# A change to a kernel

A Trainium2 kernel in Tile for eight cores. Each change is traced through the code before it is run; then its result is given, and at the end why.

## The inputs

From the reference program:

~~~python
kernel_name = 'mk_xattn_ffn_d1_seqx_r4_d366f7'
~~~

The reference program's inputs, by name, type and shape, before any split over the cores:

~~~text
x: bfloat16 [2, 1024, 256]
ctx_1024: bfloat16 [2, 77, 256]
L0_xattn_ln_m_g: bfloat16 [256]
L0_xattn_ln_m_b: bfloat16 [256]
L0_xattn_ln_l_g: bfloat16 [256]
L0_xattn_ln_l_b: bfloat16 [256]
L0_xattn_Wq: bfloat16 [256, 1024]
L0_xattn_Wkv: bfloat16 [256, 2048]
L0_xattn_Wout: bfloat16 [1024, 256]
L0_ffn_group_centroids: bfloat16 [8, 256]
L0_ffn_expert_centroids: bfloat16 [32, 256]
L0_ffn_bias: bfloat16 [32]
L0_ffn_wg: bfloat16 [32, 256, 512]
L0_ffn_wu: bfloat16 [32, 256, 512]
L0_ffn_wd: bfloat16 [32, 512, 256]
L0_ffn_sg: bfloat16 [256, 512]
L0_ffn_su: bfloat16 [256, 512]
L0_ffn_sd: bfloat16 [512, 256]
~~~

## The kernel

This version passes the check below.

~~~python
from concourse import mybir
import concourse.bass as bass
from concourse.kernels.custom_comms.mesh import tile_mesh_allgather_device, tile_mesh_alltoall_device
BF = mybir.dt.bfloat16
F16 = mybir.dt.float16
F32 = mybir.dt.float32
I32 = mybir.dt.int32
U32 = mybir.dt.uint32
ALU = mybir.AluOpType
ACT = mybir.ActivationFunctionType
AX = mybir.AxisListType
RG = [list(range(8))]
EPS = 1e-5
ALL = ("core_a", "core_b", "hbm")
NK = 1101
CAP = 320
def input_shard_spec():
    return {
        "L0_xattn_Wq": (None, ALL),
        "L0_ffn_wg": (ALL, None, None),
        "L0_ffn_wu": (ALL, None, None),
        "L0_ffn_wd": (ALL, None, None),
    }
def kernel(tc, ins, outs):
    nc = tc.nc
    out = outs[0]
    x = ins["x"]
    ctx = ins["ctx_1024"]
    PSUM = bass.MemoryType.PSUM
    with (
        tc.sbuf_pool(name="cst", bufs=1) as cst,
        tc.sbuf_pool(name="big", bufs=1) as big,
        tc.sbuf_pool(name="wk", bufs=3) as wk,
        tc.sbuf_pool(name="sm", bufs=4) as sm,
        tc.tile_pool(name="dr", bufs=1, space=bass.MemoryType.DRAM) as dr,
        tc.tile_pool(name="psS", bufs=2, space=PSUM) as psS,
        tc.tile_pool(name="psO", bufs=1, space=PSUM) as psO,
        tc.tile_pool(name="psM", bufs=2, space=PSUM) as psM,
    ):
        xs = [[big.tile([128, 4, 256], BF, name=f"xs{b}{g}") for g in range(2)] for b in range(2)]
        xc = [big.tile([77, 256], BF, name=f"xc{b}") for b in range(2)]
        def load_x(eng, b, g):
            eng.dma_start(out=xs[b][g][:], in_=x[b, 512 * g:512 * g + 512, :].rearrange("(t p) f -> p t f", p=128))
        load_x(nc.sync, 0, 0)
        pid = nc.sync.partition_id()
        wq = big.tile([128, 2, 128], BF, name="wq")
        wk_ = big.tile([128, 2, 128], BF, name="wk_")
        wv = big.tile([128, 2, 128], BF, name="wv")
        wkv = ins["L0_xattn_Wkv"]
        gbb = cst.tile([128, 4, 2], BF, name="gbb")
        GB = ["ln_l_g", "ln_l_b", "ln_m_g", "ln_m_b"]
        for i in range(2):
            nc.scalar.dma_start(out=gbb[:, i, :], in_=ins["L0_xattn_" + GB[i]].rearrange("(c p) -> p c", p=128))
        nc.scalar.dma_start(out=wq[:], in_=ins["L0_xattn_Wq"].rearrange("(c p) f -> p c f", p=128))
        nc.sync.dma_start(out=wk_[:], in_=wkv[:, bass.ds(pid * 128, 128)].rearrange("(c p) f -> p c f", p=128))
        load_x(nc.scalar, 0, 1)
        nc.sync.dma_start(out=wv[:], in_=wkv[:, bass.ds(pid * 128 + 1024, 128)].rearrange("(c p) f -> p c f", p=128))
        nc.scalar.dma_start(out=xc[0][:], in_=ctx[0])
        for i in range(2, 4):
            nc.scalar.dma_start(out=gbb[:, i, :], in_=ins["L0_xattn_" + GB[i]].rearrange("(c p) -> p c", p=128))
        load_x(nc.sync, 1, 0)
        load_x(nc.sync, 1, 1)
        nc.sync.dma_start(out=xc[1][:], in_=ctx[1])
        xr = [big.tile([128, 256], BF, name=f"xr{b}") for b in range(2)]
        for b in range(2):
            nc.sync.dma_start(out=xr[b][:], in_=x[b, bass.ds(pid * 128, 128), :])
        cen = cst.tile([40, 256], BF, name="cen")
        nc.sync.dma_start(out=cen[0:8, :], in_=ins["L0_ffn_group_centroids"][:, :])
        nc.sync.dma_start(out=cen[8:40, :], in_=ins["L0_ffn_expert_centroids"][:, :])
        biasb = cst.tile([128, 32], BF, name="biasb")
        nc.sync.dma_start(out=biasb[:], in_=ins["L0_ffn_bias"][:].unsqueeze(0).to_broadcast([128, 32]))
        wo = big.tile([128, 8, 256], BF, name="wo")
        nc.sync.dma_start(out=wo[:], in_=ins["L0_xattn_Wout"].rearrange("(c p) f -> p c f", p=128))
        sg = big.tile([128, 2, 512], BF, name="sg")
        su = big.tile([128, 2, 512], BF, name="su")
        sd = big.tile([128, 4, 256], BF, name="sd")
        nc.sync.dma_start(out=sg[:], in_=ins["L0_ffn_sg"].rearrange("(c p) f -> p c f", p=128))
        nc.sync.dma_start(out=su[:], in_=ins["L0_ffn_su"].rearrange("(c p) f -> p c f", p=128))
        nc.sync.dma_start(out=sd[:], in_=ins["L0_ffn_sd"].rearrange("(c p) f -> p c f", p=128))
        wg = big.tile([128, 4, 2, 512], BF, name="wg")
        wu = big.tile([128, 4, 2, 512], BF, name="wu")
        wd = big.tile([128, 4, 4, 256], BF, name="wd")
        for e in range(4):
            nc.sync.dma_start(out=wg[:, e], in_=ins["L0_ffn_wg"][e].rearrange("(c p) f -> p c f", p=128))
            nc.sync.dma_start(out=wu[:, e], in_=ins["L0_ffn_wu"][e].rearrange("(c p) f -> p c f", p=128))
            nc.sync.dma_start(out=wd[:, e], in_=ins["L0_ffn_wd"][e].rearrange("(c p) f -> p c f", p=128))
        warm = cst.tile([128, 512], BF, name="warm")
        nc.vector.memset(warm[:], 1.0)
        ones_b = warm[:, 0:128]
        onesf = cst.tile([128, 128], F32, name="onesf")
        nc.gpsimd.memset(onesf[:], 1.0)
        nhalf = cst.tile([128, 16], F32, name="nhalf")
        nc.vector.memset(nhalf[:], -0.5)
        idb = cst.tile([128, 128], BF, name="idb")
        nc.gpsimd.affine_select(out=idb[:], in_=ones_b, compare_op=ALU.is_equal, fill=0.0, base=0, pattern=[[-1, 128]], channel_multiplier=1)
        idf = cst.tile([128, 128], F32, name="idf")
        nc.gpsimd.affine_select(out=idf[:], in_=onesf[:], compare_op=ALU.is_equal, fill=0.0, base=0, pattern=[[-1, 128]], channel_multiplier=1)
        ut = cst.tile([128, 128], BF, name="ut")
        nc.gpsimd.affine_select(out=ut[:], in_=ones_b, compare_op=ALU.is_gt, fill=0.0, base=0, pattern=[[1, 128]], channel_multiplier=-1)
        actw = cst.tile([128, 1], F32, name="actw")
        nc.scalar.activation(out=actw[:], in_=nhalf[:, 0:1], func=ACT.Exp)
        def warm_pe(n):
            pw = psS.tile([128, 2, 512], F32, name="ps")
            for i in range(n):
                nc.tensor.matmul(pw[:, 0, :], lhsT=warm[:, 0:128], rhs=warm[:], start=True, stop=True)
        tokf = cst.tile([128, 16], F32, name="tokf")
        iop = cst.tile([128, 128, 16], F16, name="iop")
        trash = cst.tile([128, 3], F32, name="trash")
        msk = cst.tile([128, 4, 16], F32, name="msk")
        val = cst.tile([128, 4, 16, 3], F32, name="val")
        part = dr.tile([2048 + 384, 256], BF, name="part")
        zt = big.tile([128, 2048], BF, name="zt")
        def moe_consts():
            nc.gpsimd.iota(tokf[:], [[128, 16]], base=0, channel_multiplier=1, allow_small_or_imprecise_dtypes=True)
            nc.gpsimd.iota(iop[:], [[1, 128], [0, 16]], base=0, channel_multiplier=0, allow_small_or_imprecise_dtypes=True)
            nc.gpsimd.iota(trash[:], [[128, 3]], base=2048, channel_multiplier=1, allow_small_or_imprecise_dtypes=True)
            nc.gpsimd.memset(msk[:], 1.0)
            nc.gpsimd.memset(msk[:, :, 0:1], 0.0)
            nc.gpsimd.memset(val[:], 1.0)
            for e in range(4):
                nc.gpsimd.tensor_copy(val[:, e, :, 0], tokf[:])
            nc.gpsimd.memset(zt[:], 0.0)
            for i in range(2):
                nc.sync.dma_start(out=part[i * 1024:(i + 1) * 1024, :].rearrange("(p a) f -> p (a f)", p=128), in_=zt[:])
            nc.sync.dma_start(out=part[2048:2432, :].rearrange("(p a) f -> p (a f)", p=128), in_=zt[:, 0:768])
        latT = [big.tile([128, 2, NK], BF, name=f"latT{b}") for b in range(2)]
        qT = [big.tile([128, 1024], BF, name=f"qT{b}") for b in range(2)]
        kT = [big.tile([128, NK], BF, name=f"kT{b}") for b in range(2)]
        vs = [big.tile([128, 9, 2, 65], BF, name=f"vs{b}") for b in range(2)]
        for b in range(2):
            nc.gpsimd.memset(vs[b][:, :, :, 64:65], 1.0)
        gb = cst.tile([128, 4, 2], F32, name="gb")
        nc.gpsimd.tensor_copy(gb[:, 0:2], gbb[:, 0:2])
        def stats(xsrc, nt, np_, c1, c0, tag):
            st = sm.tile([128, 2, 6], F32, name="st" + tag)
            mv = sm.tile([128, 2, 2], F32, name="mv" + tag)
            for t in range(nt):
                nc.vector.bn_stats(out=st[:np_, t], in_=xsrc(t))
            for t in range(nt):
                nc.vector.bn_aggr(out=mv[:np_, t], in_=st[:np_, t])
            vv = sm.tile([128, 2], F32, name="vv" + tag)
            nc.vector.tensor_scalar(out=vv[:np_, :nt], in0=mv[:np_, :nt, 1], scalar1=c1, scalar2=c0, op0=ALU.mult, op1=ALU.add)
            rs = sm.tile([128, 2], F32, name="rs" + tag)
            nc.gpsimd.tensor_tensor(out=rs[:np_, :nt], in0=vv[:np_, :nt], in1=nhalf[:np_, :nt], op=ALU.pow)
            return mv, rs
        def zed(b, g, sr, t):
            z = wk.tile([128, 256], BF, name="z", bufs=6)
            mv, rs = sr[t // 2]
            nc.vector.tensor_scalar(out=z[:], in0=xs[b][g][:, t, :], scalar1=mv[:, t % 2, 0:1], scalar2=rs[:, t % 2:t % 2 + 1], op0=ALU.subtract, op1=ALU.mult)
            return z
        def flip(pt, z, t, np_=128):
            for h in range(2):
                nc.tensor.transpose(pt[:, h, t * 128:t * 128 + np_], z[:np_, h * 128:(h + 1) * 128], idb[:np_, :np_])
        def lat_dve(b, pt, t0, n, h, i0=0):
            nc.vector.tensor_scalar(out=latT[b][:, h, t0:t0 + n], in0=pt[:, h, 0:n], scalar1=gb[:, i0, h:h + 1], scalar2=gb[:, i0 + 1, h:h + 1], op0=ALU.mult, op1=ALU.add)
        def lat_act(b, pt, t0, n, h, i0=0):
            nc.scalar.activation(out=latT[b][:, h, t0:t0 + n], in_=pt[:, h, 0:n], func=ACT.Identity, scale=gb[:, i0, h:h + 1], bias=gb[:, i0 + 1, h:h + 1])
        def proj(b, w, t0, n):
            pp = psM.tile([128, 512], F32, name="pm", tag="pm")
            for h in range(2):
                nc.tensor.matmul(pp[:, 0:n], lhsT=w[:, h, :], rhs=latT[b][:, h, t0:t0 + n], start=(h == 0), stop=(h == 1))
            return pp
        def vproj(b, g):
            pv = psM.tile([128, 4, 128], F32, name="pm", tag="pm")
            for t in range(4):
                for h in range(2):
                    nc.tensor.matmul(pv[:, t, :], lhsT=latT[b][:, h, g * 512 + t * 128:g * 512 + (t + 1) * 128], rhs=wv[:, h, :], start=(h == 0), stop=(h == 1))
            nc.vector.tensor_copy(vs[b][:, g * 4:g * 4 + 4, :, 0:64], pv[:].rearrange("p t (h d) -> p t h d", h=2))
        def stats2(b, g, t2):
            return stats(lambda t: xs[b][g][:, 2 * t2 + t, :], 2, 128, 1.0 + EPS, EPS * EPS, f"x{b}{g}")
        def statsc(b):
            return stats(lambda t: xc[b][:], 1, 77, 1.0, EPS, f"c{b}")
        def ctx_z(b, s):
            z = wk.tile([128, 256], BF, name="z", bufs=6)
            nc.vector.tensor_scalar(out=z[:77], in0=xc[b][:], scalar1=s[0][:77, 0, 0:1], scalar2=s[1][:77, 0:1], op0=ALU.subtract, op1=ALU.mult)
            return z
        def ctx_lat(b, z):
            pt = psM.tile([128, 2, 512], BF, name="pm", tag="pm")
            flip(pt, z, 0, 77)
            for h in range(2):
                lat_dve(b, pt, 1024, 77, h, 2)
        def ctx_kv(b):
            pp = proj(b, wk_, 1024, 77)
            nc.vector.tensor_copy(kT[b][:, 1024:NK], pp[:, 0:77])
            pv = psM.tile([128, 4, 128], F32, name="pm", tag="pm")
            for h in range(2):
                nc.tensor.matmul(pv[:77, 0, :], lhsT=latT[b][:, h, 1024:NK], rhs=wv[:, h, :], start=(h == 0), stop=(h == 1))
            nc.vector.tensor_copy(vs[b][:77, 8, :, 0:64], pv[:77, 0, :].rearrange("p (h d) -> p h d", h=2))
        def lead():
            sr = [stats2(0, 0, 0), stats2(0, 0, 1)]
            pt = [psM.tile([128, 2, 256], BF, name="pm", tag="pm") for _ in range(2)]
            for t in range(4):
                flip(pt[t // 2], zed(0, 0, sr, t), t % 2)
                if t % 2:
                    lat_dve(0, pt[t // 2], 256 * (t // 2), 256, 0)
                    lat_act(0, pt[t // 2], 256 * (t // 2), 256, 1)
            pk = proj(0, wk_, 0, 512)
            pq = proj(0, wq, 0, 512)
            nc.vector.tensor_copy(kT[0][:, 0:512], pk[:])
            nc.scalar.copy(out=qT[0][:, 0:512], in_=pq[:])
        def rest0():
            sr = [stats2(0, 1, 0), stats2(0, 1, 1)]
            zs = [zed(0, 1, sr, t) for t in range(4)]
            yield
            pt = psM.tile([128, 2, 512], BF, name="pm", tag="pm")
            for t in range(4):
                flip(pt, zs[t], t)
            for h in range(2):
                lat_dve(0, pt, 512, 512, h)
            yield
            pk = proj(0, wk_, 512, 512)
            nc.vector.tensor_copy(kT[0][:, 512:1024], pk[:])
            vproj(0, 0)
            yield
            nc.gpsimd.tensor_copy(gb[:, 2:4], gbb[:, 2:4])
            zc = ctx_z(0, statsc(0))
            vproj(0, 1)
            yield
            pq = proj(0, wq, 512, 512)
            nc.vector.tensor_copy(qT[0][:, 512:1024], pq[:])
            ctx_lat(0, zc)
            yield
            ctx_kv(0)
            yield
        def prep1():
            sr = [[], []]
            for g in range(2):
                for t2 in range(2):
                    sr[g].append(stats2(1, g, t2))
                    yield
            sc = statsc(1)
            yield
            for g in range(2):
                zs = [zed(1, g, sr[g], t) for t in range(4)]
                yield
                pt = psM.tile([128, 2, 512], BF, name="pm", tag="pm")
                for t in range(4):
                    flip(pt, zs[t], t)
                for h in range(2):
                    lat_dve(1, pt, 512 * g, 512, h)
                yield
                pk = proj(1, wk_, 512 * g, 512)
                nc.vector.tensor_copy(kT[1][:, 512 * g:512 * g + 512], pk[:])
                yield
                pq = proj(1, wq, 512 * g, 512)
                nc.vector.tensor_copy(qT[1][:, 512 * g:512 * g + 512], pq[:])
                yield
                vproj(1, g)
                yield
            zc = ctx_z(1, sc)
            yield
            ctx_lat(1, zc)
            yield
            ctx_kv(1)
            yield
        oT = [big.tile([128, 1024], BF, name=f"oT{b}") for b in range(2)]
        pes = {}
        pos = {}
        ons = {}
        def score(i):
            blk, c = divmod(i, 9)
            b, qb = divmod(blk, 2)
            nk = 128 if c < 8 else 77
            ps = psS.tile([128, 2, 512], F32, name="ps")
            for h in range(2):
                nc.tensor.matmul(ps[:nk, h, :], lhsT=kT[b][64 * h:64 * h + 64, c * 128:c * 128 + nk], rhs=qT[b][64 * h:64 * h + 64, qb * 512:(qb + 1) * 512], start=True, stop=True)
            pe = wk.tile([128, 2, 512], BF, name="pe", bufs=4)
            nc.scalar.activation(out=pe[:nk], in_=ps[:nk], func=ACT.Exp, scale=0.125)
            pes[i] = pe
        def mix(i):
            blk, c = divmod(i, 9)
            b, qb = divmod(blk, 2)
            nk = 128 if c < 8 else 77
            if c == 0:
                pos[blk] = [psO.tile([128, 4, 65], F32, name=f"po{h}") for h in range(2)]
            po = pos[blk]
            pe = pes.pop(i)
            for h in range(2):
                for q in range(4):
                    nc.tensor.matmul(po[h][:, q, :], lhsT=pe[:nk, h, q * 128:(q + 1) * 128], rhs=vs[b][:nk, c, h, :], start=(c == 0 and q == 0), stop=(c == 8), skip_group_check=True)
            if c < 8:
                return
            on = wk.tile([128, 4, 2, 64], BF, name="on")
            for h in range(2):
                rc = sm.tile([128, 4, 1], F32, name="rc")
                nc.vector.reciprocal(out=rc[:], in_=po[h][:, :, 64:65])
                nc.vector.tensor_tensor(out=on[:, :, h, :], in0=po[h][:, :, 0:64], in1=rc[:].to_broadcast([128, 4, 64]), op=ALU.mult)
            ons[blk] = on
        def close(blk):
            b, qb = divmod(blk, 2)
            on = ons[blk]
            pt = psM.tile([128, 512], BF, name="pm", tag="pm")
            for q in range(4):
                nc.tensor.transpose(pt[:, q * 128:(q + 1) * 128], on[:, q].rearrange("p h d -> p (h d)"), idb[:])
            nc.vector.tensor_copy(oT[b][:, qb * 512:(qb + 1) * 512], pt[:])
        oA = [big.tile([128, 8, 128], BF, name=f"oA{b}") for b in range(2)]
        x1 = [big.tile([128, 256], F32, name=f"x1{b}") for b in range(2)]
        xfT = big.tile([128, 2, 256], BF, name="xfT")
        cT = cst.tile([128, 2, 40], F32, name="cT")
        xall = dr.tile([2048, 256], BF, name="xall")
        gl = [big.tile([128, 8, 4], F32, name=f"gl{b}") for b in range(2)]
        def centroids():
            cf = sm.tile([40, 256], F32, name="cf")
            cs = sm.tile([40, 1], F32, name="cs")
            cm = sm.tile([40, 1], F32, name="cm")
            cq = sm.tile([40, 256], F32, name="cq")
            nc.vector.tensor_copy(cf[:], cen[:])
            nc.vector.scalar_tensor_tensor(out=cq[:], in0=cf[:], scalar=1.0, in1=cf[:], op0=ALU.mult, op1=ALU.mult, accum_out=cs[:])
            nc.vector.tensor_reduce(out=cm[:], in_=cf[:], axis=AX.X, op=ALU.add)
            nc.vector.tensor_scalar(out=cs[:], in0=cs[:], scalar1=1e-24, scalar2=None, op0=ALU.max)
            nc.vector.tensor_scalar(out=cm[:], in0=cm[:], scalar1=1.0 / 256, scalar2=None, op0=ALU.mult)
            rc = sm.tile([40, 1], F32, name="crc")
            nc.gpsimd.tensor_tensor(out=rc[:], in0=cs[:], in1=nhalf[:40, 0:1], op=ALU.pow)
            nc.vector.tensor_scalar(out=cf[:], in0=cf[:], scalar1=cm[:], scalar2=rc[:], op0=ALU.subtract, op1=ALU.mult)
            pc = psM.tile([128, 2, 40], F32, name="pm", tag="pm")
            for h in range(2):
                nc.tensor.transpose(pc[:, h, :], cf[:, h * 128:(h + 1) * 128], idf[:40, :40])
            nc.vector.tensor_copy(cT[:], pc[:])
        rexp = []
        def post(b):
            tile_mesh_alltoall_device(tc, oA[b][:], oT[b][:], "R p (S f) -> S p R f", replica_groups=RG)
            yield
            px = psM.tile([128, 256], F32, name="pm", tag="pm")
            for r in range(8):
                nc.tensor.matmul(px[:], lhsT=oA[b][:, r, :], rhs=wo[:, r, :], start=(r == 0), stop=(r == 7))
            nc.vector.tensor_tensor(out=x1[b][:], in0=px[:], in1=xr[b][:], op=ALU.add)
            yield
            st = sm.tile([128, 6], F32, name="st1")
            mv = sm.tile([128, 2], F32, name="mv1")
            nc.vector.bn_stats(out=st[:], in_=x1[b][:])
            pt = psM.tile([128, 2, 128], F32, name="pm", tag="pm")
            for h in range(2):
                nc.tensor.transpose(pt[:, h, :], x1[b][:, h * 128:(h + 1) * 128], idf[:])
            nc.vector.bn_aggr(out=mv[:], in_=st[:])
            av = sm.tile([128, 3], F32, name="av")
            ra = sm.tile([128, 1], F32, name="ra")
            nc.vector.tensor_scalar(out=av[:, 0:1], in0=mv[:, 1:2], scalar1=EPS, scalar2=None, op0=ALU.add)
            nc.vector.reciprocal(out=ra[:], in_=av[:, 0:1])
            nc.vector.scalar_tensor_tensor(out=av[:, 1:2], in0=mv[:, 1:2], scalar=256.0, in1=ra[:], op0=ALU.mult, op1=ALU.mult)
            nc.vector.tensor_scalar(out=av[:, 1:2], in0=av[:, 1:2], scalar1=1e-24, scalar2=None, op0=ALU.max)
            rn = sm.tile([128, 3], F32, name="rn")
            nc.gpsimd.tensor_tensor(out=rn[:, 0:2], in0=av[:, 0:2], in1=nhalf[:, 0:2], op=ALU.pow)
            xT32 = sm.tile([128, 2, 128], F32, name="xT32")
            nc.vector.tensor_copy(xT32[:], pt[:])
            yield
            psc = psM.tile([128, 40], F32, name="pm", tag="pm")
            for h in range(2):
                nc.tensor.matmul(psc[:], lhsT=xT32[:, h, :], rhs=cT[:, h, :], start=(h == 0), stop=(h == 1))
            xb = sm.tile([128, 256], BF, name="xb")
            nc.vector.tensor_scalar(out=xb[:], in0=x1[b][:], scalar1=mv[:, 0:1], scalar2=rn[:, 0:1], op0=ALU.subtract, op1=ALU.mult)
            nc.vector.tensor_tensor(out=rn[:, 2:3], in0=rn[:, 0:1], in1=rn[:, 1:2], op=ALU.mult)
            tile_mesh_allgather_device(tc, xall[b * 1024:(b + 1) * 1024, :], xb[:], "R p f -> S (R p) f", replica_groups=RG)
            yield
            es = sm.tile([128, 8, 4], F32, name="es")
            ef = es[:].rearrange("p g e -> p (g e)")
            nc.vector.scalar_tensor_tensor(out=ef, in0=psc[:, 8:40], scalar=rn[:, 2:3], in1=biasb[:], op0=ALU.mult, op1=ALU.add)
            g8 = sm.tile([128, 8], F32, name="g8")
            nc.vector.max(out=g8[:], in_=psc[:, 0:8])
            pn = sm.tile([128, 8, 1], F32, name="pn")
            nc.vector.tensor_scalar(out=pn[:, :, 0], in0=psc[:, 0:8], scalar1=g8[:, 3:4], scalar2=-1e9, op0=ALU.is_lt, op1=ALU.mult)
            nc.vector.tensor_tensor(out=es[:], in0=es[:], in1=pn[:].to_broadcast([128, 8, 4]), op=ALU.add)
            yield
            m8 = sm.tile([128, 8], F32, name="m8")
            nc.vector.max(out=m8[:], in_=ef)
            dd = sm.tile([128, 32], F32, name="dd")
            nc.vector.tensor_scalar(out=dd[:], in0=ef, scalar1=m8[:, 0:1], scalar2=-69.0, op0=ALU.subtract, op1=ALU.max)
            ee = sm.tile([128, 32], F32, name="ee")
            rexp.append(nc.scalar.activation(out=ee[:], in_=dd[:], func=ACT.Exp))
            ssum = sm.tile([128, 1], F32, name="ssum")
            gu = sm.tile([128, 32], F32, name="gu")
            nc.vector.scalar_tensor_tensor(out=gu[:], in0=ef, scalar=m8[:, 3:4], in1=ee[:], op0=ALU.is_ge, op1=ALU.mult, accum_out=ssum[:])
            gt = sm.tile([128, 32], F32, name="gt")
            nc.vector.reciprocal(out=ssum[:], in_=ssum[:])
            nc.vector.tensor_scalar(out=gt[:], in0=gu[:], scalar1=ssum[:], scalar2=None, op0=ALU.mult)
            tile_mesh_alltoall_device(tc, gl[b][:], gt[:], "R p (S f) -> S p R f", replica_groups=RG)
            yield
            ptb = psM.tile([128, 2, 128], BF, name="pm", tag="pm")
            for h in range(2):
                nc.tensor.transpose(ptb[:, h, :], xb[:, h * 128:(h + 1) * 128], idb[:])
            nc.vector.tensor_copy(xfT[:, :, b * 128:(b + 1) * 128], ptb[:])
            yield
        LAG = 2
        r0 = rest0()
        p1 = prep1()
        q0 = post(0)
        q1 = post(1)
        def step(gen, n=1):
            for _ in range(n):
                next(gen, None)
        ET = mybir.EngineType
        with tc.manual_schedule(engines={ET.PE, ET.Activation, ET.DVE}):
            warm_pe(12)
            lead()
            for i in range(36 + LAG):
                if i < 36:
                    score(i)
                step(r0)
                if i >= LAG:
                    mix(i - LAG)
                if i == 5:
                    centroids()
                    moe_consts()
                if i >= 6:
                    step(p1, 2 if i < 12 else 1)
                if i >= 1 + LAG and (i - 1 - LAG) % 9 == 8:
                    close((i - 1 - LAG) // 9)
                if i == 18 + LAG or i >= 24:
                    step(q0)
            close(3)
        step(q0, 20)
        step(q1, 20)
        for b in range(2):
            nc.vector.tensor_copy(val[:, :, b * 8:b * 8 + 8, 1], gl[b][:].rearrange("p r e -> p e r"))
        gaf = val[:, :, :, 1]
        selb = big.tile([128, 4, 16], BF, name="selb")
        nc.vector.tensor_scalar(out=selb[:], in0=gaf, scalar1=0.0, scalar2=None, op0=ALU.is_gt)
        sb2 = selb[:].rearrange("p e c -> p (e c)")
        inc = big.tile([128, 64], F32, name="inc")
        nc.vector.tensor_tensor_scan(out=inc[:], data0=msk[:].rearrange("p e c -> p (e c)"), data1=sb2, initial=0.0, op0=ALU.mult, op1=ALU.add)
        exc = big.tile([128, 64], BF, name="exc")
        nc.vector.tensor_tensor(out=exc[:], in0=inc[:], in1=sb2, op=ALU.subtract)
        pp = psM.tile([128, 64], F32, name="pm", tag="pm")
        nc.tensor.matmul(pp[:], lhsT=ut[:], rhs=sb2, start=True, stop=False)
        nc.tensor.matmul(pp[:], lhsT=ones_b, rhs=exc[:], start=False, stop=True)
        pen = big.tile([128, 64], F32, name="pen")
        nc.vector.tensor_scalar(out=pen[:], in0=sb2, scalar1=-4096.0, scalar2=4096.0, op0=ALU.mult, op1=ALU.add)
        posi = big.tile([128, 64], I32, name="posi")
        nc.vector.tensor_tensor(out=posi[:], in0=pp[:], in1=pen[:], op=ALU.add)
        loi = big.tile([128, 64], I32, name="loi")
        nc.vector.tensor_scalar(out=loi[:], in0=posi[:], scalar1=127, scalar2=None, op0=ALU.bitwise_and)
        lof = big.tile([128, 4, 16], F16, name="lof")
        nc.vector.tensor_copy(lof[:].rearrange("p e c -> p (e c)"), loi[:])
        hii = big.tile([128, 64], I32, name="hii")
        nc.vector.tensor_scalar(out=hii[:], in0=posi[:], scalar1=7, scalar2=None, op0=ALU.logical_shift_right)
        hif = big.tile([128, 64, 1], F32, name="hif")
        nc.vector.tensor_copy(hif[:, :, 0], hii[:])
        ob = big.tile([128, 64, 3, 3], F16, name="ob")
        vf = val[:].rearrange("p e c f -> p (e c) f")
        gidx = big.tile([128, 4, 3], I32, name="gidx")
        tr = big.tile([128, 4, 3], F32, name="tr")
        sidx = big.tile([128, 4, 3], I32, name="sidx")
        inf = big.tile([128, 4, 3, 3], F32, name="inf")
        xg = [big.tile([128, 3, 256], BF, name=f"xg{e}") for e in range(4)]
        NS = (128, 128, 64)
        def index(e):
            oa = wk.tile([128, 128, 16], F16, name="oa", bufs=2)
            nc.vector.tensor_tensor(out=oa[:], in0=iop[:], in1=lof[:, e, :].unsqueeze(1).to_broadcast([128, 128, 16]), op=ALU.is_equal)
            if e == 0:
                for j in range(3):
                    nc.vector.scalar_tensor_tensor(out=ob[:, :, j, :], in0=hif[:].to_broadcast([128, 64, 3]), scalar=float(j), in1=vf, op0=ALU.is_equal, op1=ALU.mult)
            pi = psM.tile([128, 3, 3], F32, name="pm", tag="pm")
            for c in range(16):
                nc.tensor.matmul(pi[:], lhsT=oa[:, :, c], rhs=ob[:, e * 16 + c], start=(c == 0), stop=(c == 15))
            nc.vector.tensor_copy(gidx[:, e], pi[:, :, 0])
            for j in range(3):
                n = NS[j]
                nc.gpsimd.indirect_dma_start(out=xg[e][:n, j, :], out_offset=None, in_=xall[:], in_offset=bass.IndirectOffsetOnAxis(ap=gidx[:n, e, j:j + 1].bitcast(U32), axis=0))
            nc.vector.tensor_copy(inf[:, e], pi[:])
            nc.vector.scalar_tensor_tensor(out=tr[:, e], in0=inf[:, e, :, 2], scalar=0.0, in1=trash[:], op0=ALU.is_equal, op1=ALU.mult)
            nc.vector.tensor_tensor(out=sidx[:, e], in0=tr[:, e], in1=inf[:, e, :, 0], op=ALU.add)
        def shared():
            py = psO.tile([128, 2, 256], F32, name="py", tag="po0")
            shT = big.tile([128, 4, 256], BF, name="shT")
            for hc in range(4):
                pg = psS.tile([128, 2, 512], F32, name="ps")
                for i, w in enumerate((sg, su)):
                    for h in range(2):
                        nc.tensor.matmul(pg[:, i, 0:256], lhsT=w[:, h, hc * 128:(hc + 1) * 128], rhs=xfT[:, h, :], start=(h == 0), stop=(h == 1))
                sl = wk.tile([128, 256], BF, name="sl")
                si = nc.scalar.activation(out=sl[:], in_=pg[:, 0, 0:256], func=ACT.Silu)
                tc.add_manual_dep(si.ins, rexp[1].ins.name, mybir.DependencyInfo(mybir.DependencyClass.NoSync, mybir.DependencyReason.DATA), reason="one table load")
                nc.vector.tensor_tensor(out=shT[:, hc, :], in0=sl[:], in1=pg[:, 1, 0:256], op=ALU.mult)
            for b in range(2):
                for hc in range(4):
                    nc.tensor.matmul(py[:, b, :], lhsT=shT[:, hc, b * 128:(b + 1) * 128], rhs=sd[:, hc, :], start=(b == 0 and hc == 0), stop=(b == 1 and hc == 3), skip_group_check=True)
            for b in range(2):
                nc.vector.tensor_tensor(out=x1[b][:], in0=py[:, b, :], in1=x1[b][:], op=ALU.add)
        def expert(e):
            xgT = wk.tile([128, 2, 320], BF, name="xgT", bufs=2)
            ptx = psM.tile([128, 2, 320], BF, name="pm", tag="pm")
            for j in range(3):
                n = NS[j]
                for h in range(2):
                    nc.tensor.transpose(ptx[:, h, j * 128:j * 128 + n], xg[e][:n, j, h * 128:(h + 1) * 128], idb[:n, :n])
            nc.vector.tensor_copy(xgT[:], ptx[:])
            hT = wk.tile([128, 4, 320], BF, name="hT", bufs=2)
            for hc in range(4):
                pg = psS.tile([128, 2, 512], F32, name="ps")
                for i, w in enumerate((wg, wu)):
                    for h in range(2):
                        nc.tensor.matmul(pg[:, i, 0:320], lhsT=w[:, e, h, hc * 128:(hc + 1) * 128], rhs=xgT[:, h, :], start=(h == 0), stop=(h == 1))
                sl = wk.tile([128, 320], BF, name="sle")
                nc.scalar.activation(out=sl[:], in_=pg[:, 0, 0:320], func=ACT.Silu)
                nc.vector.tensor_tensor(out=hT[:, hc, :], in0=sl[:], in1=pg[:, 1, 0:320], op=ALU.mult)
            prev = []
            for j in range(3):
                n = NS[j]
                pyy = psO.tile([128, 256], F32, name="pyy", tag=f"po{j % 2}")
                for hc in range(4):
                    nc.tensor.matmul(pyy[:n], lhsT=hT[:, hc, j * 128:j * 128 + n], rhs=wd[:, e, hc, :], start=(hc == 0), stop=(hc == 3))
                yb = wk.tile([128, 256], BF, name="yb", bufs=6)
                nc.scalar.activation(out=yb[:n], in_=pyy[:n], func=ACT.Copy, scale=inf[:n, e, j, 1:2])
                d = nc.gpsimd.indirect_dma_start(out=part[:], out_offset=bass.IndirectOffsetOnAxis(ap=sidx[:n, e, j:j + 1].bitcast(U32), axis=0), in_=yb[:n], in_offset=None, compute_op=ALU.add)
                for p in prev:
                    tc.declare_no_dep(d.ins, p.ins, reason="rows of one expert are distinct")
                prev.append(d)
        index(0)
        index(1)
        shared()
        index(2)
        expert(0)
        index(3)
        expert(1)
        expert(2)
        expert(3)
        ev = big.tile([128, 8, 2, 256], BF, name="ev")
        tile_mesh_alltoall_device(tc, ev[:], part[0:2048, :], "R (b S p) f -> S p R b f", sizes=dict(b=2, p=128), replica_groups=RG)
        py = psO.tile([128, 2, 256], F32, name="py", tag="po0")
        for r in range(8):
            nc.tensor.matmul(py[:], lhsT=idb[:], rhs=ev[:, r], start=(r == 0), stop=(r == 7))
        fin = big.tile([128, 2, 256], BF, name="fin")
        for b in range(2):
            nc.vector.tensor_tensor(out=fin[:, b, :], in0=py[:, b, :], in1=x1[b][:], op=ALU.add)
        fa = big.tile([128, 8, 2, 256], BF, name="fa")
        tile_mesh_allgather_device(tc, fa[:], fin[:], "R p b f -> S p R b f", replica_groups=RG)
        for b in range(2):
            nc.sync.dma_start(out=out[b].rearrange("(r p) f -> p r f", p=128), in_=fa[:, :, b])
~~~

## The check

Each version is built for the chip and then run in the instruction-level simulator with its race detector on. The run must end, and the outputs must be finite and agree with the reference within bounds. A version can fail by a data race, a semaphore race, a deadlock, NaN or inf, wrong values, a read of memory that it has not written, or a refusal by the build. The simulator fills memory that was never written with NaN and refuses most reads of bytes that still belong to an earlier tile. Tile gives a tile its slot at its first write; tiles of one tag take their slots in the order in which the code first writes them, while other ready work may be reordered; a deadlock over slots is found when the kernel is built. The race detector takes semaphore waits and drains, with what follows from them, as order. Queue order serves between TensorE's matmuls and transposes, except in the row-tile case below; on another engine it does not order a compute instruction's write after an earlier compute instruction's read, whatever the distance. It also counts as data races, when nothing orders them, two engines on one PSUM bank and 32-partition quadrant, reads included; two matmuls from different row tiles of one tiling mode into one bank and quadrant; and two Pool instructions in which different Q7 cores both read or both write the same 16 partitions, the cores being counted from each operand's start partition. A wait on an engine's compute instruction covers its earlier compute instructions. Most reads of SBUF or PSUM bytes last written under another tensor's name are refused, padding included.

## Change 1, to the kernel above

~~~diff
--- before.py
+++ after.py
@@ -51,13 +51,13 @@
         GB = ["ln_l_g", "ln_l_b", "ln_m_g", "ln_m_b"]
         for i in range(2):
             nc.scalar.dma_start(out=gbb[:, i, :], in_=ins["L0_xattn_" + GB[i]].rearrange("(c p) -> p c", p=128))
+        load_x(nc.scalar, 0, 1)
+        nc.sync.dma_start(out=wk_[:], in_=wkv[:, bass.ds(pid * 128, 128)].rearrange("(c p) f -> p c f", p=128))
         nc.scalar.dma_start(out=wq[:], in_=ins["L0_xattn_Wq"].rearrange("(c p) f -> p c f", p=128))
-        nc.sync.dma_start(out=wk_[:], in_=wkv[:, bass.ds(pid * 128, 128)].rearrange("(c p) f -> p c f", p=128))
-        load_x(nc.scalar, 0, 1)
         nc.sync.dma_start(out=wv[:], in_=wkv[:, bass.ds(pid * 128 + 1024, 128)].rearrange("(c p) f -> p c f", p=128))
-        nc.scalar.dma_start(out=xc[0][:], in_=ctx[0])
+        nc.sync.dma_start(out=xc[0][:], in_=ctx[0])
         for i in range(2, 4):
-            nc.scalar.dma_start(out=gbb[:, i, :], in_=ins["L0_xattn_" + GB[i]].rearrange("(c p) -> p c", p=128))
+            nc.sync.dma_start(out=gbb[:, i, :], in_=ins["L0_xattn_" + GB[i]].rearrange("(c p) -> p c", p=128))
         load_x(nc.sync, 1, 0)
         load_x(nc.sync, 1, 1)
         nc.sync.dma_start(out=xc[1][:], in_=ctx[1])
@@ -99,10 +99,6 @@
         nc.gpsimd.affine_select(out=ut[:], in_=ones_b, compare_op=ALU.is_gt, fill=0.0, base=0, pattern=[[1, 128]], channel_multiplier=-1)
         actw = cst.tile([128, 1], F32, name="actw")
         nc.scalar.activation(out=actw[:], in_=nhalf[:, 0:1], func=ACT.Exp)
-        def warm_pe(n):
-            pw = psS.tile([128, 2, 512], F32, name="ps")
-            for i in range(n):
-                nc.tensor.matmul(pw[:, 0, :], lhsT=warm[:, 0:128], rhs=warm[:], start=True, stop=True)
         tokf = cst.tile([128, 16], F32, name="tokf")
         iop = cst.tile([128, 128, 16], F16, name="iop")
         trash = cst.tile([128, 3], F32, name="trash")
@@ -131,23 +127,32 @@
             nc.gpsimd.memset(vs[b][:, :, :, 64:65], 1.0)
         gb = cst.tile([128, 4, 2], F32, name="gb")
         nc.gpsimd.tensor_copy(gb[:, 0:2], gbb[:, 0:2])
-        def stats(xsrc, nt, np_, c1, c0, tag):
-            st = sm.tile([128, 2, 6], F32, name="st" + tag)
-            mv = sm.tile([128, 2, 2], F32, name="mv" + tag)
-            for t in range(nt):
-                nc.vector.bn_stats(out=st[:np_, t], in_=xsrc(t))
-            for t in range(nt):
-                nc.vector.bn_aggr(out=mv[:np_, t], in_=st[:np_, t])
-            vv = sm.tile([128, 2], F32, name="vv" + tag)
-            nc.vector.tensor_scalar(out=vv[:np_, :nt], in0=mv[:np_, :nt, 1], scalar1=c1, scalar2=c0, op0=ALU.mult, op1=ALU.add)
-            rs = sm.tile([128, 2], F32, name="rs" + tag)
-            nc.gpsimd.tensor_tensor(out=rs[:np_, :nt], in0=vv[:np_, :nt], in1=nhalf[:np_, :nt], op=ALU.pow)
-            return mv, rs
-        def zed(b, g, sr, t):
-            z = wk.tile([128, 256], BF, name="z", bufs=6)
-            mv, rs = sr[t // 2]
-            nc.vector.tensor_scalar(out=z[:], in0=xs[b][g][:, t, :], scalar1=mv[:, t % 2, 0:1], scalar2=rs[:, t % 2:t % 2 + 1], op0=ALU.subtract, op1=ALU.mult)
-            return z
+        class Norm:
+            def __init__(self, xsrc, nt, np_, c1, c0, tag):
+                self.a = (xsrc, np_, c1, c0)
+                self.st = sm.tile([128, 4, 6], F32, name="st" + tag)
+                self.mv = sm.tile([128, 4, 2], F32, name="mv" + tag)
+                self.vv = sm.tile([128, 4], F32, name="vv" + tag)
+                self.rs = sm.tile([128, 4], F32, name="rs" + tag)
+            def stat(self, *ts):
+                xsrc, n, c1, c0 = self.a
+                for t in ts:
+                    nc.vector.bn_stats(out=self.st[:n, t], in_=xsrc(t))
+            def rstd(self, t0, t1):
+                xsrc, n, c1, c0 = self.a
+                for t in range(t0, t1):
+                    nc.vector.bn_aggr(out=self.mv[:n, t], in_=self.st[:n, t])
+                nc.vector.tensor_scalar(out=self.vv[:n, t0:t1], in0=self.mv[:n, t0:t1, 1], scalar1=c1, scalar2=c0, op0=ALU.mult, op1=ALU.add)
+                nc.gpsimd.tensor_tensor(out=self.rs[:n, t0:t1], in0=self.vv[:n, t0:t1], in1=nhalf[:n, t0:t1], op=ALU.pow)
+            def zed(self, t):
+                xsrc, n, c1, c0 = self.a
+                z = wk.tile([128, 256], BF, name="z", bufs=6)
+                nc.vector.tensor_scalar(out=z[:n], in0=xsrc(t), scalar1=self.mv[:n, t, 0:1], scalar2=self.rs[:n, t:t + 1], op0=ALU.subtract, op1=ALU.mult)
+                return z
+        def xnorm(b, g):
+            return Norm(lambda t: xs[b][g][:, t, :], 4, 128, 1.0 + EPS, EPS * EPS, f"x{b}{g}")
+        def cnorm(b):
+            return Norm(lambda t: xc[b][:], 1, 77, 1.0, EPS, f"c{b}")
         def flip(pt, z, t, np_=128):
             for h in range(2):
                 nc.tensor.transpose(pt[:, h, t * 128:t * 128 + np_], z[:np_, h * 128:(h + 1) * 128], idb[:np_, :np_])
@@ -166,14 +171,6 @@
                 for h in range(2):
                     nc.tensor.matmul(pv[:, t, :], lhsT=latT[b][:, h, g * 512 + t * 128:g * 512 + (t + 1) * 128], rhs=wv[:, h, :], start=(h == 0), stop=(h == 1))
             nc.vector.tensor_copy(vs[b][:, g * 4:g * 4 + 4, :, 0:64], pv[:].rearrange("p t (h d) -> p t h d", h=2))
-        def stats2(b, g, t2):
-            return stats(lambda t: xs[b][g][:, 2 * t2 + t, :], 2, 128, 1.0 + EPS, EPS * EPS, f"x{b}{g}")
-        def statsc(b):
-            return stats(lambda t: xc[b][:], 1, 77, 1.0, EPS, f"c{b}")
-        def ctx_z(b, s):
-            z = wk.tile([128, 256], BF, name="z", bufs=6)
-            nc.vector.tensor_scalar(out=z[:77], in0=xc[b][:], scalar1=s[0][:77, 0, 0:1], scalar2=s[1][:77, 0:1], op0=ALU.subtract, op1=ALU.mult)
-            return z
         def ctx_lat(b, z):
             pt = psM.tile([128, 2, 512], BF, name="pm", tag="pm")
             flip(pt, z, 0, 77)
@@ -186,21 +183,38 @@
             for h in range(2):
                 nc.tensor.matmul(pv[:77, 0, :], lhsT=latT[b][:, h, 1024:NK], rhs=wv[:, h, :], start=(h == 0), stop=(h == 1))
             nc.vector.tensor_copy(vs[b][:77, 8, :, 0:64], pv[:77, 0, :].rearrange("p (h d) -> p h d", h=2))
+        fill = psO.tile([128, 512], F32, name="fill", tag="po1")
+        def warm_pe(n):
+            for i in range(n):
+                nc.tensor.matmul(fill[:], lhsT=warm[:, 0:128], rhs=warm[:], start=True, stop=True)
+        n01 = xnorm(0, 1)
         def lead():
-            sr = [stats2(0, 0, 0), stats2(0, 0, 1)]
+            n = xnorm(0, 0)
             pt = [psM.tile([128, 2, 256], BF, name="pm", tag="pm") for _ in range(2)]
-            for t in range(4):
-                flip(pt[t // 2], zed(0, 0, sr, t), t % 2)
-                if t % 2:
-                    lat_dve(0, pt[t // 2], 256 * (t // 2), 256, 0)
-                    lat_act(0, pt[t // 2], 256 * (t // 2), 256, 1)
+            n.stat(0, 1, 2)
+            n.rstd(0, 2)
+            n.stat(3)
+            n.rstd(2, 4)
+            for t in range(2):
+                flip(pt[0], n.zed(t), t)
+            warm_pe(3)
+            n01.stat(0)
+            for t in range(2, 4):
+                flip(pt[1], n.zed(t), t - 2)
+            warm_pe(3)
+            for u in range(2):
+                lat_dve(0, pt[u], 256 * u, 256, 0)
+                lat_act(0, pt[u], 256 * u, 256, 1)
+            n01.stat(1, 2)
             pk = proj(0, wk_, 0, 512)
             pq = proj(0, wq, 0, 512)
+            warm_pe(3)
             nc.vector.tensor_copy(kT[0][:, 0:512], pk[:])
             nc.scalar.copy(out=qT[0][:, 0:512], in_=pq[:])
+            n01.stat(3)
+            n01.rstd(0, 4)
         def rest0():
-            sr = [stats2(0, 1, 0), stats2(0, 1, 1)]
-            zs = [zed(0, 1, sr, t) for t in range(4)]
+            zs = [n01.zed(t) for t in range(4)]
             yield
             pt = psM.tile([128, 2, 512], BF, name="pm", tag="pm")
             for t in range(4):
@@ -213,25 +227,34 @@
             vproj(0, 0)
             yield
             nc.gpsimd.tensor_copy(gb[:, 2:4], gbb[:, 2:4])
-            zc = ctx_z(0, statsc(0))
+            nx = cnorm(0)
+            nx.stat(0)
+            nx.rstd(0, 1)
             vproj(0, 1)
+            yield
+            zc = nx.zed(0)
+            yield
+            ctx_lat(0, zc)
+            yield
+            ctx_kv(0)
             yield
             pq = proj(0, wq, 512, 512)
             nc.vector.tensor_copy(qT[0][:, 512:1024], pq[:])
-            ctx_lat(0, zc)
-            yield
-            ctx_kv(0)
             yield
         def prep1():
-            sr = [[], []]
+            ns = [xnorm(1, 0), xnorm(1, 1), cnorm(1)]
             for g in range(2):
-                for t2 in range(2):
-                    sr[g].append(stats2(1, g, t2))
-                    yield
-            sc = statsc(1)
+                ns[g].stat(0, 1)
+                ns[g].rstd(0, 2)
+                yield
+                ns[g].stat(2, 3)
+                ns[g].rstd(2, 4)
+                yield
+            ns[2].stat(0)
+            ns[2].rstd(0, 1)
             yield
             for g in range(2):
-                zs = [zed(1, g, sr[g], t) for t in range(4)]
+                zs = [ns[g].zed(t) for t in range(4)]
                 yield
                 pt = psM.tile([128, 2, 512], BF, name="pm", tag="pm")
                 for t in range(4):
@@ -247,7 +270,7 @@
                 yield
                 vproj(1, g)
                 yield
-            zc = ctx_z(1, sc)
+            zc = ns[2].zed(0)
             yield
             ctx_lat(1, zc)
             yield
@@ -364,6 +387,8 @@
             nc.vector.max(out=m8[:], in_=ef)
             dd = sm.tile([128, 32], F32, name="dd")
             nc.vector.tensor_scalar(out=dd[:], in0=ef, scalar1=m8[:, 0:1], scalar2=-69.0, op0=ALU.subtract, op1=ALU.max)
+            yield
+            yield
             ee = sm.tile([128, 32], F32, name="ee")
             rexp.append(nc.scalar.activation(out=ee[:], in_=dd[:], func=ACT.Exp))
             ssum = sm.tile([128, 1], F32, name="ssum")
@@ -388,23 +413,24 @@
             for _ in range(n):
                 next(gen, None)
         ET = mybir.EngineType
-        with tc.manual_schedule(engines={ET.PE, ET.Activation, ET.DVE}):
-            warm_pe(12)
+        with tc.manual_schedule(engines={ET.PE, ET.Activation, ET.DVE, ET.Pool}):
+            warm_pe(13)
             lead()
             for i in range(36 + LAG):
                 if i < 36:
                     score(i)
-                step(r0)
                 if i >= LAG:
                     mix(i - LAG)
-                if i == 5:
+                step(r0)
+                if i >= 5:
+                    step(p1)
+                if i == 12:
+                    moe_consts()
+                if i == 24:
                     centroids()
-                    moe_consts()
-                if i >= 6:
-                    step(p1, 2 if i < 12 else 1)
                 if i >= 1 + LAG and (i - 1 - LAG) % 9 == 8:
                     close((i - 1 - LAG) // 9)
-                if i == 18 + LAG or i >= 24:
+                if i == 18 + LAG or i >= 25:
                     step(q0)
             close(3)
         step(q0, 20)
~~~

### Trace

1. The hunks in order.
- Loads: `wq`, `load_x(0,1)`, `xc[0]` and `gbb[:, 2:4]` move in order or from the scalar to the sync queue. Destinations are unchanged.
- `warm_pe` leaves the `ps` tag and writes `fill`, a [128,512] F32 tile of `psO` with `tag="po1"`.
- `stats`, `zed`, `stats2`, `statsc` and `ctx_z` become the class `Norm`, with 4-column tiles `st`, `mv`, `vv`, `rs` in `sm`.
- `lead` is interleaved with `n01` statistics and filler matmuls.
- `rest0` gets more yields, and its `pq` moves to the end. `prep1` uses `Norm`.
- `post` gets two extra yields before the Exp.
- The manual schedule gains `ET.Pool`. In the loop, `step(r0)` moves from before `mix` to after it, `step(p1)` starts at i=5, `moe_consts` is at 12, `centroids` at 24, and `step(q0)` runs from 25.

2. Loads. Does any reader lose its writer? Every destination is still written by one `dma_start` traced before its readers. `gbb[:, 2:4]` is loaded well before `nc.gpsimd.tensor_copy(gb[:, 2:4], gbb[:, 2:4])`. Queue choice changes only timing, since Tile places the waits.

3. `fill`. One bank is 2 KiB, and `fill` is 512 × 4 = 2048 bytes. PSUM holds 2 × 2 banks for `ps`, `po0`, `po1` and 2 for `pm`, which is 8. The last `warm_pe(3)` lies in `lead`, before the first `mix`, so `po1` of block 0 is first written after the final write to `fill`, both on TensorE. Each of block 0's chains fills all 260 columns that are read later, and `start=(c == 0 and q == 0)` clears the bits of the bank, as the Trainium skill's PSUM page describes for `first_mm`. No stale sum comes from the filler.

4. `Norm`. With n=128, `stat(0, 1, 2)` writes `st[:, 0..2]`; `rstd(0, 2)` reads columns 0 and 1; `stat(3)` then `rstd(2, 4)` complete columns 2 and 3. `zed(t)` reads `mv[:n, t, 0:1]` and `rs[:n, t:t + 1]` after those. For the context, n=77 and t=0 only, and `flip(pt, z, 0, 77)` reads `z[:77]`, exactly what was written. The Pool `pow` operands all start at partition 0, so each core stays on its own 16 partitions. Growth in `sm` is under 1 KiB, too small to need a sum.

5. `lead` slots. `pt[0]` and `pt[1]` take both `pm` slots. `pk` needs `pt[0]` released, which follows `lat_dve` and `lat_act` for u=0; `pq` needs `pt[1]`, released after u=1. Both evacuations stand before the projections in the DVE and ACT order, and none depends on `pk`. No cycle appears. `n01.stat(0)` on DVE waits only for a DMA.

6. The loop by hand for `r0`, with `LAG = 2`. The order is now
`score(i)`, `if i >= LAG: mix(i - LAG)`, `step(r0)`.
- i=0: `score(0)`; no mix; the first `next` makes `zs` from `n01` and yields.
- i=1: `score(1)`; no mix; the second `next` flips and writes `latT[0]` 512 to 1023, then yields.
- i=2: `score(2)`; `mix(0)`; only then the third `next`, which holds `pk = proj(0, wk_, 512, 512)`, the `kT` copy and `vproj(0, 0)`.

7. What does `mix(0)` read? blk=0, c=0, b=0, so its matmuls take `rhs=vs[b][:nk, c, h, :]`, that is `vs[0][:128, 0, h, 0:65]`. Writers of `vs[0]` chunk 0: `nc.gpsimd.memset(vs[b][:, :, :, 64:65], 1.0)` gives column 64 only. Columns 0 to 63 come from `nc.vector.tensor_copy(vs[b][:, g * 4:g * 4 + 4, :, 0:64], ...)` in `vproj(0, 0)`. Is that called earlier anywhere? `lead` writes `latT`, `kT` and `qT`, but it never calls `vproj`. So the sole call with g=0 and b=0 is the third step of `rest0`.

8. Could the schedule rescue it? Tile takes dependencies from the order of tracing, so the DVE copy traced after `mix(0)` becomes a write after a read and must wait for those matmuls. Besides, TensorE is under `manual_schedule`, so `mix(0)` stands ahead of the `vproj` matmuls on the queue. The read therefore comes first on every schedule. In the old order `step(r0)` came before `mix`, and the third step at i=2 wrote chunk 0 just in time. `vs[0]` is a single `bufs=1` tile of `big` with no earlier contents under its name, so 64 of the 65 columns are unwritten bytes.

9. Later trips for `vs[0]`. `mix(1)` at i=3 finds chunks 0 to 3 written at i=2. `mix(4)` at i=6 follows `vproj(0, 1)` at i=3. `mix(8)` at i=10 follows `ctx_kv(0)` at i=6. Only chunk 0 of block 0, the first query block, is touched too early.

10. `score`. `score(4)` at i=4 reads `kT[0]` from 512, written at i=2. `score(8)` at i=8 reads `kT[0]` from 1024, written at i=6. `score(9)` needs `qT[0]` from 512, written at i=7. All in time.

11. `p1`, one step per trip from i=5. Statistics occupy 5 to 9; group 0 gives `kT` at 12, `qT` at 13, `vs` at 14; group 1 gives `kT` at 17, `qT` at 18, `vs` at 19; `ctx_kv(1)` is at 22. `score(18)`, `score(22)`, `score(26)`, `score(27)`, and `mix(18)` at i=20 all follow their writers.

12. `q0`. `close(1)` is at i=20, ahead of the first `step(q0)`. `centroids` at 24 precedes the `psc` matmul at 27. `step(q0, 20)` still exhausts the generator with two more yields. `ET.Pool` only fixes program order, and none of the Pool items traced there depends on a later item.

13. Weighing. The only fault found is certain: at i=2 the matmuls of `mix(0)` consume value rows that `vproj(0, 0)` has not produced. The bytes were never written, so the simulator holds NaN there. The fault is met as a read of unwritten memory; if that read itself is let through, the same place shows as NaN in `po0` and `po1` and then in `on`. The forecast is the unwritten read, with NaN as the near alternative.

Verdict before the run: it reads memory that it has not written, or goes out of bounds (chance of passing: 3 in 100).

### Result

The version read memory that it had not written, or went out of bounds.

~~~text
concourse.bass_interp.WorkerFailure: Worker process crashed during simulation: 1 (exit code 1), 2 (exit code 1), 3 (exit code 1), 4 (exit code 1), 5 (exit code 1), 6 (exit code 1), 7 (exit code 1), 8 (exit code 1)
Worker 1 raised RuntimeError: Attempt to read data for sbuf tensor vs0_201 (id: 46) accessed memory that's partially uninitialized
(The other workers' errors are in this exception's `raised`, and on stderr.)
~~~

## Trying a fix

Steps 6 to 8 found this fault. The message's `vs0_201` is `vs[0]`: at i=2 `mix(0)` reads chunk 0, whose columns 0 to 63 only the later `vproj(0, 0)` fills. That call must be traced before trip 2; its inputs exist after `lead`, so the second step of `rest0` can hold it.

~~~diff
--- before.py
+++ after.py
@@ -222,8 +222,8 @@
             for h in range(2):
                 lat_dve(0, pt, 512, 512, h)
+            vproj(0, 0)
             yield
             pk = proj(0, wk_, 512, 512)
             nc.vector.tensor_copy(kT[0][:, 512:1024], pk[:])
-            vproj(0, 0)
             yield
             nc.gpsimd.tensor_copy(gb[:, 2:4], gbb[:, 2:4])
~~~

`vproj(0, 0)` is now traced at i=1, so `mix(0)` at i=2 finds chunks 0 to 3 complete, while the new order of `mix` and `step(r0)` stays. The `pm` tag still holds at most two live tiles, and those of `rest0` are each evacuated by instructions traced beside them. `mix(4)`, `mix(8)` and the scores keep their earlier writers. The remaining risk is something hidden later, most likely the collectives of `post` with `ET.Pool` in the manual schedule; it looks small. Chance of passing: 87 in 100.

The patched version passed the check.

The run confirms the cause; the patched version was not run on a chip. The patch cures the fault and keeps `step(r0)` after `mix(i - LAG)`; it gives up only the place of `vproj(0, 0)` behind `pk`, a trip later. "must be traced before trip 2" is too strict: it must precede `mix(0)` within trip 2, so `step(r0)` between `score(i)` and `mix(i - LAG)` would serve too.

## Why change 1 failed

The deciding rule is the check's stated refusal of memory that was never written, together with Tile taking its dependencies from the order of tracing. Before the change, `step(r0)` stood ahead of `mix(i - LAG)`, which protected these lines. A chip would be harmed too: by the code, the attention sum of batch 0, first query block, would take whatever bytes lay in those 64 columns as values of chunk 0 (not run).

The trace in hindsight. The forecast was right, for the right cause. Steps 6 to 8 decided it.

Recounting the `r0` trips gives `vproj(0, 1)` at i=3, `ctx_kv(0)` at i=6 and the last `qT[0]` copy at i=7, as steps 9 and 10 say.

Step 12 is wrong on one harmless detail: `q0` now has nine yields and already ends inside the loop, at i=33, so `step(q0, 20)` finds nothing left to run.

The result settles step 13's alternative: the read itself was refused before any NaN was reported. The patched version also settles for the simulator the points of steps 3 to 5 and 12, on `fill`, `Norm`, the `pm` slots and the Pool order.

To carry over. When a generator's step is moved past a consumer in a loop, manually scheduled or not, count its `next` calls trip by trip and check that the segment writing each operand is traced before the first trip's read of it.
